# Transformer layer: rotary causal attention, layer norms, capacity-limited top-1 expert routing

A Trainium2 kernel in raw Bass, and a series of changes to it. Each change is traced through the code, then its result is given.

Sixteen sequences pass through a software pipeline: step `s` works on sequences `n` = s + 2 down to `e` = s - 3 at different stages, and ACT, DVE and PE cut each step into 14 slots. DVE builds the rotated Q and K in `rot`; ACT and Pool split it into the bf16 terms `rot_1`, `rot_2` and `rot_3`, which SP writes to the DRAM tensor `plain` and loads back as matmul operands. PE computes scores once for row maxima and once for the exponentials, then the weighted sums, the output projection and the experts. ACT does the exponentials and PSUM copies, Pool fills `v_diag` and finishes the output. Named semaphores count completions per sequence, and `after(eng, name, t, per, k)` waits for t * per + k, clamped at B * per for plain integers and skipped when not positive.

## The inputs

The reference program's inputs, by name, type and shape:

~~~text
L0_attn_x: float32 [16, 256, 128]
L0_attn_wq: float32 [128, 128]
L0_attn_bq: float32 [128]
L0_attn_wk: float32 [128, 128]
L0_attn_bk: float32 [128]
L0_attn_wv: float32 [128, 128]
L0_attn_bv: float32 [128]
L0_attn_wo: float32 [128, 128]
L0_attn_bo: float32 [128]
L0_ffn_wg: float32 [128, 8]
L0_ffn_W: float32 [8, 128, 128]
L0_ffn_b: float32 [8, 128]
~~~

## The kernel

This version passes the check below. Parts that the changes do not touch are left out, as marked.

~~~python
import numpy as np
import concourse.bass as bass
from concourse import mybir
from contextlib import ExitStack
B, S, D = 16, 256, 128
H, HD = 16, 8
E = 8
TOK_TILES = S // 128
CAPACITY = B * S // E
PAIRS, PH = 8, 2
BLK = 64
NBLK = S // BLK
TERMS = 6
Q_PARTS, K_PARTS = ((0, 1, 2), (3, 4), (5,)), ((0, 3, 5), (1, 4), (2,))
SCORE_ROWS = PH * HD * TERMS
MAX_ROWS = 3 * (H // 2)
EPS = 1e-5
NEG = -3.0e9
BIG = float(2.0 ** 100)
SCALE = float(1.0 / np.sqrt(np.float32(HD)))
V_PITCH = 128 + PH * HD
V_ROW = PAIRS * V_PITCH
CHUNKS = [((j,), (2 * h, 2 * h + 1)) for j in range(2) for h in range(4)]
CHUNKS += [((2,), (0, 1, 2, 3)), ((2,), (4, 5, 6, 7)), ((3,), tuple(range(PAIRS)))]
NCH = len(CHUNKS)
B_SLOT, PV_SLOT, SLOTS = 2, 3, NCH + 3
EARLY = 2
CONSTS = {}
# ... lines 29 to 35 left out
NCONST = _layout()
def width(j):
    return S - BLK * j
def group_columns(chunk):
    return sum(width(j) for j in chunk[0])
def columns_of(chunk):
    return group_columns(chunk) * len(chunk[1])
def parts_of(chunk):
    blocks, groups = chunk
    return [(j, g, group_columns(chunk) * i + sum(width(b) for b in blocks[:n]))
            for i, g in enumerate(groups) for n, j in enumerate(blocks)]
def layer_kernel(nc, x, wq, bq, wk, bk, wv, bv, wo, bo, wg, W, b, const, expert_rows, out):
    f32, fr, bf = mybir.dt.float32, mybir.dt.float32r, mybir.dt.bfloat16
    ALU, ACT, AX = mybir.AluOpType, mybir.ActivationFunctionType, mybir.AxisListType
# ... lines 50 to 52 left out
    plain = nc.dram_tensor("plain_parts", shape, bf, kind="Internal").ap()
    with ExitStack() as ctx:
        def sb(name, shape, dt=f32):
            return ctx.enter_context(nc.sbuf_tensor(name, shape, dt))
        def pb(name, shape):
            return ctx.enter_context(nc.psum_tensor(name, shape, f32))
        def sem(name):
            return ctx.enter_context(nc.semaphore(name))
        cst = sb("cst", [128, NCONST])
        def C(name, rows=slice(0, 128)):
            at, w = CONSTS[name]
            return cst[rows, at:at + w]
# ... lines 65 to 72 left out
        PR = 3
# ... lines 74 to 105 left out
        weighted, sums = sb("weighted", [128, S]), sb("sums", [128, S])
        inv_den = sb("inv_den", [128, S])
        attn = sb("attn", [128, S])
        x_res, x_bias = sb("x_res", [128, 2, 128]), sb("x_bias", [128, 2, 128])
# ... lines 110 to 120 left out
        kept, n_kept, gate_kept = sb("kept", [128, 2, E]), sb("n_kept", [128, 2]), sb("gate_kept", [128, 2])
        route = sb("route", [128, S], fr)
        ps_a = [pb(f"ps_a{i}", [128, 512]) for i in range(2)]
        ps_b = [pb(f"ps_b{i}", [128, 512]) for i in range(2)]
        ps_pv = pb("ps_pv", [128, 2, S])
        ps_m = pb("ps_m", [128, 2, 512])
        ps_n = pb("ps_n", [128, 512])
        ps_log = ps_n[:, 0:4 * E].rearrange("p (t w e) -> p t w e", t=2, w=2)
        ps_loc = ps_n[:, 32:32 + 2 * E].rearrange("p (t e) -> p t e", t=2)
        ps_route = ps_n[0:E, 64:64 + S]
        names = []
        names += """w_loaded late_loaded tables_loaded x_loaded res_loaded parts_written
                    aops_loaded0 aops_loaded1 bops_loaded0 bops_loaded1 maxrows_loaded stored""".split()
        names += """start_dve start_pool start_act swapped w_split bias_ps bias_done late_dve late_pe""".split()
        names += """xt_ready xh_done xl_done qk_ready roped rot_done""".split()
        names += """rot1_done rest_done rot2_done rot3_done""".split()
        names += """a_ready a_taken widened parted ex_ready maxrows_done v_ready vrows_done v_done""".split()
        names += """b_ready exp_done pv_ready""".split()
        names += """pv_copied sums_copied den_done normed xb_done y_ready z1_done st1_done mv1_done ve1_done
                    rs1_done x1_done""".split()
        names += """x1t_ready x1h_done x1l_done logits_ready logits_done top_done below_done egate_done gate_sum
                    gate_done rank_done first_done chosen_done seen_done loc_ready route_done nkept_done gk_done
                    moe_ready moe_taken""".split()
        names += """z2_done st2_done mv2_done ve2_done rs2_done out_done""".split()
        s_ = {name: sem(name) for name in names}
        def after(eng, name, t, per=1, k=0):
            n = t * per + k
            if isinstance(n, int):
                n = min(n, B * per)
                if n <= 0:
                    return
            eng.wait_ge(s_[name], n)
        def parts_free(eng, a):
            after(eng, "parts_written", a, PARTS_WRITTEN)
        def of_seq(v, t):
            return v[t] if isinstance(t, int) else v[bass.ds(t, 1)].squeeze(0)
        def diag_block(t, g, j):
            return t[:, g, j, :, :].rearrange("p h r -> p (h r)")
        def diag_rows(t, hl):
            n = HD * TERMS
            return t[n * hl:n * hl + n, :, :, hl, :].rearrange("p g j r -> p (g j) r")
        def head_rows(parts, hl):
            return parts[hl].rearrange("d t g (j r) -> (d t) (g j) r", r=BLK)
        def max_part(i):
            return max_parts[:, :, 0:2 * MAX_ROWS].rearrange("p j (half t m) -> p j half t m", half=2, t=3)[:, :, :, i, :]
        def by_half(t):
            return t[:, :, :].rearrange("p j (half m) -> p j half m", half=2)
        def is_step(s, which):
            return isinstance(s, int) and s == which
        def has(t):
            return not isinstance(t, int) or 0 <= t < B
# ... lines 172 to 178 left out
        def all_steps(eng, step):
            for s in range(-2, 3):
                step(s, s % 2, lambda o: (s + o) // 2)
            with eng.Fori(0, (B - 6) // 2) as u:
                for k in range(2):
                    step(u * 2 + (3 + k), (3 + k) % 2, lambda o: u + (3 + k + o) // 2)
            for s in range(B - 3, B + 2):
                step(s, s % 2, lambda o: (s + o) // 2)
        W_LOADED, LATE_LOADED = 7 * 16, 5 * 16
        PARTS_WRITTEN, OPS_LOADED = 2 * TERMS * 16, (1 + PH) * 16
# ... lines 189 to 203 left out
            def step(s, p, half):
                n, a, b, c, d, e = s + 2, s + 1, s, s - 1, s - 2, s - 3
                q = 1 - p
                if has(n) and not is_step(s, -2):
                    after(sp, "xt_ready", n)
                    sp.dma_start(x_in[:, :, :], of_seq(x_t, n)).then_inc(s_["x_loaded"], 16)
                if has(d):
                    after(sp, "xb_done", d)
                    sp.dma_start(x_res[:, :, :], of_seq(x_t, d)).then_inc(s_["res_loaded"], 16)
                if has(a):
                    def write(src, part, done):
                        after(sp, done, a, 1, 1)
                        sp.nop(nofuse=True)
                        for qk, taus in ((0, Q_PARTS[part]), (1, K_PARTS[part])):
                            for tau in taus:
                                sp.dma_start(of_seq(plain, a)[qk, :, :, tau].rearrange("h d g x -> (h d) (g x)"),
                                             src[:, qk, :]).then_inc(s_["parts_written"], 16)
                    write(rot_1, 0, "rot1_done")
                    write(rot_2, 1, "rot2_done")
                    write(rot_3, 2, "rot3_done")
                    after(sp, "parts_written", a, PARTS_WRITTEN, PARTS_WRITTEN)
                    sp.nop(nofuse=True)
                    qp, kp = of_seq(plain, a)[0], of_seq(plain, a)[1]
                    if is_step(s, -1) or is_step(s, 0):
                        sp.wait_ge(s_["start_pool"], 1 + 2 * a)
                    after(sp, "a_ready", a - 2, NCH, NCH)
                    sp.dma_start(k_plain[q][0:SCORE_ROWS, :, :], kp.rearrange("h d t g x -> (h d t) g x"))\
                        .then_inc(s_[f"aops_loaded{q}"], 16)
                    for hl in range(PH):
                        sp.dma_start(diag_rows(q_diag[q], hl), head_rows(qp, hl)).then_inc(s_[f"aops_loaded{q}"], 16)
                if has(b):
                    if is_step(s, 0) or is_step(s, 1):
                        sp.wait_ge(s_["start_pool"], 2 + 2 * b)
                    after(sp, "pv_ready", b - 2, NCH, NCH)
                    sp.nop(nofuse=True)
                    kp, qp = of_seq(plain, b)[1], of_seq(plain, b)[0]
                    sp.dma_start(q_plain[p][0:SCORE_ROWS, :, :], qp.rearrange("h d t g x -> (h d t) g x"))\
                        .then_inc(s_[f"bops_loaded{p}"], 16)
                    for hl in range(PH):
                        sp.dma_start(diag_rows(k_diag[p], hl), head_rows(kp, hl)).then_inc(s_[f"bops_loaded{p}"], 16)
            all_steps(sp, step)
        @block.gpsimd
        def _(pool):
# ... lines 247 to 252 left out
            def output(e):
                inverse_deviation(mv2, rs2, 2, e)
                after(pool, "rs2_done", e, 1, 1)
                after(pool, "stored", e, 16)
                pool.nop(nofuse=True)
                for t in range(2):
                    last = pool.tensor_scalar(y_out[:, t, :], z2[:, t, :], mv2[:, t, 0:1], rs2[:, t:t + 1],
                                              ALU.subtract, ALU.mult)
                last.then_inc(s_["out_done"], 1)
                after(pool, "out_done", e, 1, 1)
                pool.nop(nofuse=True)
                pool.dma_start(of_seq(out_t, e), y_out[:, :, :]).then_inc(s_["stored"], 16)
            def words(v):
                return v.bitcast(f32)
            pool.memset(minus_half[:, :], -0.5)
            pool.memset(max_parts[:, :, :], 0.0)
            pool.memset(words(q_diag[0][:, :, :, :, :].rearrange("p g j h r -> p (g j h r)")), 0.0)
            pool.memset(words(k_plain[0][:, :, :].rearrange("p g x -> p (g x)")), 0.0).then_inc(s_["start_pool"], 1)
            pool.memset(route_rows[:, :].bitcast(f32), 0.0)
            pool.memset(words(k_diag[0][:, :, :, :, :].rearrange("p g j h r -> p (g j h r)")), 0.0)
            pool.memset(words(q_plain[0][:, :, :].rearrange("p g x -> p (g x)")), 0.0).then_inc(s_["start_pool"], 1)
            def start_late():
                pool.memset(words(q_diag[1][:, :, :, :, :].rearrange("p g j h r -> p (g j h r)")), 0.0)
                pool.memset(words(k_plain[1][:, :, :].rearrange("p g x -> p (g x)")), 0.0).then_inc(s_["start_pool"], 1)
                pool.memset(seen[:, :], 0.0)
                pool.memset(words(k_diag[1][:, :, :, :, :].rearrange("p g j h r -> p (g j h r)")), 0.0)
                pool.memset(words(q_plain[1][:, :, :].rearrange("p g x -> p (g x)")), 0.0).then_inc(s_["start_pool"], 1)
            def step(s, p, half):
                n, a, b, c, d, e = s + 2, s + 1, s, s - 1, s - 2, s - 3
                if has(a):
                    after(pool, "rot1_done", a, 1, 1)
                    parts_free(pool, a)
                    pool.tensor_tensor(rot_rest[:, :, :], rot[:, :, :], rot_1[:, :, :], ALU.subtract)\
                        .then_inc(s_["rest_done"], 1)
                    after(pool, "rest_done", a, 1, 1)
                    pool.nop(nofuse=True)
                    pool.tensor_copy(rot_2[:, :, :], rot_rest[:, :, :]).then_inc(s_["rot2_done"], 1)
                    after(pool, "rot2_done", a, 1, 1)
                    pool.tensor_tensor(rot_3[:, :, :], rot_rest[:, :, :], rot_2[:, :, :], ALU.subtract)\
                        .then_inc(s_["rot3_done"], 1)
                if has(d):
                    after(pool, "res_loaded", d, 16, 16)
                    after(pool, "z1_done", d)
                    if is_step(s, 2):
                        pool.wait_ge(s_["late_dve"], 4)
                    pool.tensor_tensor(x_bias[:, :, :], x_res[:, :, :],
                                       out_bias[:, :].unsqueeze(1).broadcast_to([128, 2, 128]), ALU.add)\
                        .then_inc(s_["xb_done"], 1)
                    inverse_deviation(mv1, rs1, 1, d)
                if is_step(s, -1):
                    start_late()
                if has(b):
                    after(pool, "vrows_done", b, 1, 1)
                    after(pool, "pv_ready", b - 2, NCH, NCH)
                    if has(d):
                        after(pool, "rs1_done", d, 1, 1)
                    if has(a):
                        after(pool, "rot3_done", a, 1, 1)
                    pool.nop(nofuse=True)
                    for jj in range(2):
                        for hl in range(PH):
                            dst = v_diag[p][BLK * hl:BLK * hl + BLK, jj:NBLK:2, :].rearrange("p t (g c) -> p t g c", c=V_PITCH)
                            src = v_rows[BLK * jj:BLK * jj + BLK, :, :].rearrange("p t (g c) -> p t g c", g=PAIRS)
                            last = pool.tensor_copy(dst[:, :, :, HD * hl:HD * hl + HD], src[:, :, :, HD * hl:HD * hl + HD])
                    last.then_inc(s_["v_done"], 1)
                    after(pool, "v_done", b, 1, 1)
                if has(d):
                    after(pool, "loc_ready", d, 1, 1)
                    for t in range(TOK_TILES):
                        pool.tensor_tensor(seen[:, :], seen[:, :], chosen[:, t, :], ALU.add).then_inc(s_["seen_done"], 1)
                        after(pool, "seen_done", d, 2, t + 1)
                if has(e):
                    output(e)
            all_steps(pool, step)
            output(B - 1)
            pool.wait_ge(s_["stored"], 16 * B)
        @block.scalar
        def _(act):
            def mark_heads(p):
                act.wait_ge(s_["tables_loaded"], 16)
                act.wait_ge(s_["start_pool"], 2 + 2 * p)
                rows = slice(SCORE_ROWS, SCORE_ROWS + MAX_ROWS)
                for g in range(PAIRS):
                    at = PH * (g % 4)
                    last = act.activation(k_diag[p][rows, g, :, :, :],
                                          C("max_sel", rows)[:, at:at + PH].unsqueeze(1).unsqueeze(3)
                                          .broadcast_to([MAX_ROWS, NBLK, PH, BLK]), ACT.Copy)
                last.then_inc(s_["start_act"], 1)
            def copy_pairs(to, at):
                act.activation(to[0:64, :], ps_pv[64 * at:64 * at + 64, 0, :], ACT.Copy)
                return act.activation(to[64:128, :], ps_pv[64 - 64 * at:128 - 64 * at, 1, :], ACT.Copy)
            act.wait_ge(s_["start_dve"], 1)
            act.activation(v_diag[1][:, :, :], zero[:, :].unsqueeze(2).broadcast_to([128, NBLK, V_ROW]), ACT.Copy)\
                .then_inc(s_["start_act"], 1)
            def step(s, p, half):
                n, a, b, c, d = s + 2, s + 1, s, s - 1, s - 2
                for slot in range(SLOTS):
                    k = slot - B_SLOT
                    if has(c) and 0 <= k < NCH:
                        cols = columns_of(CHUNKS[k])
                        after(act, "b_ready", c, NCH, k + 1)
                        after(act, "pv_ready", c, NCH, k + 1 - PR)
                        act.activation(probs[:, k % PR, 0:cols], ps_b[k % 2][:, 0:cols], ACT.Exp, scale=SCALE)\
                            .then_inc(s_["exp_done"], 1)
                    if slot == 0 and has(d):
                        copy_pairs(weighted, 0).then_inc(s_["pv_copied"], 1)
                    if slot == 7 and has(d):
                        after(act, "x1t_ready", d, 1, 1)
                        act.activation(x1t_hi[:, :], ps_n[:, 0:S], ACT.Copy).then_inc(s_["x1h_done"], 1)
                    if slot == 7 and has(n):
                        after(act, "xt_ready", n, 1, 1)
                        after(act, "v_ready", n - 2, 1, 1)
                        act.activation(xt_hi[p][:, :], ps_m[:, 1, 0:S], ACT.Copy).then_inc(s_["xh_done"], 1)
                    if slot == 8 and has(b):
                        after(act, "v_ready", b, 1, 1)
                        after(act, "v_done", b)
                        act.activation(v_rows[:, :, :], ps_m[:, 0, 0:256].rearrange("p (t c) -> p t c", t=2), ACT.Copy)\
                            .then_inc(s_["vrows_done"], 1)
                    if slot == 1 and has(a):
                        after(act, "rot_done", a, 1, 1)
                        parts_free(act, a)
                        act.activation(rot_1[:, :, :], rot[:, :, :], ACT.Copy).then_inc(s_["rot1_done"], 1)
                    if slot == 6 and (is_step(s, -1) or is_step(s, 0)):
                        mark_heads(a)
                    if slot == 11 and has(b):
                        after(act, "ex_ready", b, 1, 1)
                        after(act, "maxrows_loaded", b, 2 * 16)
                        for jj in range(2):
                            last = act.activation(max_rows[:, :].rearrange("m (i jj r) -> m jj i r", i=2, jj=2)[:, jj],
                                                  ps_n[64 * jj:64 * jj + 2 * MAX_ROWS, 0:2 * BLK]
                                                  .rearrange("m (i r) -> m i r", i=2), ACT.Copy)
                        last.then_inc(s_["maxrows_done"], 1)
                        after(act, "maxrows_done", b, 1, 1)
                        after(act, "pv_ready", b - 2, NCH, NCH)
                        for half_at in range(2):
                            act.dma_start(q_plain[p][SCORE_ROWS:SCORE_ROWS + MAX_ROWS, 4 * half_at:4 * half_at + 4, :],
                                          max_rows[MAX_ROWS * half_at:MAX_ROWS * half_at + MAX_ROWS, :].unsqueeze(1)
                                          .broadcast_to([MAX_ROWS, 4, S])).then_inc(s_["maxrows_loaded"], 16)
                    if slot == 13 and has(c):
                        after(act, "pv_ready", c, NCH, NCH)
                        after(act, "normed", c)
                        copy_pairs(sums, 1).then_inc(s_["sums_copied"], 1)
                    if slot == 10 and has(d):
                        after(act, "below_done", d, 1, 1)
                        act.activation(e_gate[:, :, :], below[:, :, :], ACT.Exp).then_inc(s_["egate_done"], 1)
            all_steps(act, step)
        @block.vector
        def _(dve):
            dve.memset(zero[:, :], 0.0).then_inc(s_["start_dve"], 1)
            dve.memset(one[:, :], 1.0)
            dve.memset(v_diag[0][:, :, :], 0.0).then_inc(s_["start_dve"], 1)
            dve.wait_ge(s_["w_loaded"], W_LOADED)
# ... lines 405 to 410 left out
            def as_drawn(v):
                return v.rearrange("p (g h d) -> p g h d", g=PAIRS, h=PH)
            def group_last(v):
                return v.rearrange("p (h d g) -> p g h d", g=PAIRS, h=PH)
# ... lines 415 to 427 left out
            dve.wait_ge(s_["bias_ps"], 1)
            dve.tensor_copy(bias_cols[:, :], ps_n[:, 0:5]).then_inc(s_["bias_done"], 1)
            dve.wait_ge(s_["bias_done"], 1)
            def start_late():
                dve.tensor_copy(bv_wide[:, :], bias_cols[:, 4:5].broadcast_to([128, 128])).then_inc(s_["late_dve"], 1)
                dve.wait_ge(s_["late_pe"], 1)
                turned_w = ps_m[:, :, :].rearrange("p a (e f) -> p (a e) f", e=4)
                dve.tensor_copy(we_hi[:, :, :], turned_w).then_inc(s_["late_dve"], 1)
                dve.wait_ge(s_["late_dve"], 2)
                dve.tensor_tensor(we_lo[:, :, :], turned_w, we_hi[:, :, :].bitcast(f32), ALU.subtract)\
                    .then_inc(s_["late_dve"], 1)
                dve.wait_ge(s_["late_pe"], 2)
                dve.tensor_copy(out_bias[:, :], ps_n[:, 0:128]).then_inc(s_["late_dve"], 1)
                dve.tensor_copy(ident_bf[:, :], C("ident"))
                dve.tensor_copy(mask_a_bf[:, :], C("mask_a"))
                dve.tensor_copy(mask_b_bf[:, :], C("mask_b"))
                dve.tensor_copy(stacked_bf[:, :], C("stacked"))
                dve.tensor_copy(before_bf[:, :], C("before"))
                dve.memset(ones_bf[:, :], 1.0)
                dve.memset(route[:, :].bitcast(f32), 1.0)
                dve.wait_ge(s_["late_loaded"], LATE_LOADED)
                dve.tensor_copy(wg_parts[:, 0, :], wg_in[:, :])
                dve.wait_ge(s_["start_pool"], 2)
                dve.tensor_copy(route_rows[0:E, :], rows_in[:, :])
                dve.tensor_copy(route_rows[32:33, :], b_row[:, :]).then_inc(s_["late_dve"], 1)
                dve.wait_ge(s_["late_dve"], 5)
                dve.tensor_tensor(route_rows[64:65, :], b_row[:, :], route_rows[32:33, :].bitcast(f32), ALU.subtract)
                dve.tensor_tensor(wg_parts[:, 1, :], wg_in[:, :], wg_parts[:, 0, :].bitcast(f32), ALU.subtract)\
                    .then_inc(s_["late_dve"], 1)
                dve.wait_ge(s_["start_dve"], 2)
                dve.wait_ge(s_["start_act"], 1)
                for p in range(2):
                    wide = v_diag[p][:, :, :].rearrange("p t (g c) -> p t g c", c=V_PITCH)
                    ones_of = C("head_cols").unsqueeze(1).unsqueeze(1).broadcast_to([128, NBLK, 4, PH * HD])
                    dve.tensor_copy(wide[:, :, 0:4, 64:80], ones_of)
                    last = dve.tensor_copy(wide[:, :, 3:7, 80:96], ones_of)
                last.then_inc(s_["late_dve"], 1)
            def norm_stats(z, st, mv, n, d):
                after(dve, f"z{n}_done", d, 1, 1)
                for t in range(2):
                    dve.bn_stats(st[:, t, :], z[:, t, :]).then_inc(s_[f"st{n}_done"], 1)
                for t in range(2):
                    after(dve, f"st{n}_done", d, 2, t + 1)
                    dve.nop(nofuse=True)
                    dve.bn_aggr(mv[:, t, :], st[:, t, :]).then_inc(s_[f"mv{n}_done"], 1)
            def add_experts(e):
                after(dve, "out_done", e)
                for t in range(2):
                    after(dve, "moe_taken", e, 2, t + 1)
                    after(dve, "gk_done", e, 1, 1)
                    last = dve.scalar_tensor_tensor(out=z2[:, t, :], in0=y_sel[:, t, :], scalar=gate_kept[:, t:t + 1],
                                                    in1=x1[:, t, :], op0=ALU.mult, op1=ALU.add)
                last.then_inc(s_["z2_done"], 1)
            def select(d, t):
                after(dve, "moe_ready", d, 2, t + 1)
                dve.tensor_reduce(y_sel[:, t, :], ps_m[:, :, :].rearrange("p a (e f) -> p f (a e)", e=4),
                                  AX.X, ALU.max).then_inc(s_["moe_taken"], 1)
            def step(s, p, half):
                n, a, b, c, d, e = s + 2, s + 1, s, s - 1, s - 2, s - 3
                for slot in range(SLOTS):
                    t, k = maxima_at(slot, a, b)
                    if t is not None:
                        after(dve, "a_ready", t, NCH, k + 1)
                        if k == 0:
                            after(dve, "widened", t)
                        blocks, groups = CHUNKS[k]
                        scores = ps_a[k % 2][:, 0:columns_of(CHUNKS[k])].rearrange("p (g x) -> p g x", g=len(groups))
                        col = 0
                        for j in blocks:
                            last = dve.tensor_reduce(row_max[:, NBLK - 1 - j, groups[0]:groups[-1] + 1],
                                                     scores[:, :, col:col + width(j)], AX.X, ALU.max)
                            col += width(j)
                        last.then_inc(s_["a_taken"], 1)
                    if slot in (12, 13) and has(d):
                        select(d, slot - 12)
                    if slot in (1, 2) and has(d):
                        after(dve, "sums_copied", d, 1, 1)
                        half_cols = slice(128 * (slot - 1), 128 * slot)
                        dve.reciprocal(inv_den[:, half_cols], sums[:, half_cols]).then_inc(s_["den_done"], 1)
                    if slot == 2 and has(d):
                        after(dve, "pv_copied", d, 1, 1)
                        after(dve, "y_ready", d)
                        after(dve, "den_done", d, 2, 2)
                        dve.tensor_tensor(attn[:, :], weighted[:, :], inv_den[:, :], ALU.mult).then_inc(s_["normed"], 1)
                    if slot == 3 and has(e):
                        add_experts(e)
                    if slot == 4 and has(d):
                        after(dve, "y_ready", d, 1, 1)
                        after(dve, "xb_done", d, 1, 1)
                        dve.tensor_tensor(z1[:, :, :], ps_n[:, 0:2 * 128].rearrange("p (t f) -> p t f", t=2),
                                          x_bias[:, :, :], ALU.add).then_inc(s_["z1_done"], 1)
                        norm_stats(z1, st1, mv1, 1, d)
                    if slot == 5 and has(d):
                        after(dve, "rs1_done", d, 1, 1)
                        for t in range(2):
                            dve.tensor_scalar(x1[:, t, :], z1[:, t, :], mv1[:, t, 0:1], rs1[:, t:t + 1],
                                              ALU.subtract, ALU.mult).then_inc(s_["x1_done"], 1)
                    if slot == 11 and has(e):
                        norm_stats(z2, st2, mv2, 2, e)
                    if slot == 7 and has(d):
                        after(dve, "x1h_done", d, 1, 1)
                        dve.tensor_tensor(x1t_lo[:, :], ps_n[:, 0:S], x1t_hi[:, :].bitcast(f32), ALU.subtract)\
                            .then_inc(s_["x1l_done"], 1)
                    if slot == 8 and has(n):
# ... lines 532 to 534 left out
                    if slot == 9 and has(b):
# ... lines 536 to 541 left out
                        after(dve, "widened", b, 1, 1)
                        dve.tensor_copy(max_part(0), by_half(max_wide)).then_inc(s_["parted"], 1)
                        after(dve, "parted", b, 4, 1)
                        dve.tensor_tensor(by_half(max_rest), by_half(max_wide), max_part(0), ALU.subtract)\
                            .then_inc(s_["parted"], 1)
                        after(dve, "parted", b, 4, 2)
                        dve.tensor_copy(max_part(1), by_half(max_rest)).then_inc(s_["parted"], 1)
                        after(dve, "parted", b, 4, 3)
                        dve.tensor_tensor(max_part(2), by_half(max_rest), max_part(1), ALU.subtract)\
                            .then_inc(s_["parted"], 1)
                    if slot == 9 and has(d):
                        after(dve, "logits_ready", d, 1, 1)
# ... lines 554 to 558 left out
                        dve.tensor_tensor(below[:, :, :], logits[:, :, :], top[:, :].unsqueeze(2).broadcast_to([128, 2, E]),
                                          ALU.subtract).then_inc(s_["below_done"], 1)
                        after(dve, "below_done", d, 1, 1)
                        dve.scalar_tensor_tensor(out=rank[:, :, :], in0=below[:, :, :], scalar=0.0,
# ... lines 563 to 572 left out
                    if slot == 10 and has(d):
                        after(dve, "egate_done", d, 1, 1)
                        dve.tensor_reduce(e_sum[:, :], e_gate[:, :, :], AX.X, ALU.add).then_inc(s_["gate_sum"], 1)
                        after(dve, "gate_sum", d, 1, 1)
                        dve.reciprocal(gate[:, :], e_sum[:, :]).then_inc(s_["gate_done"], 1)
                        after(dve, "loc_ready", d, 1, 1)
                        dve.tensor_scalar(route[0:E, :], ps_route, -1.0, BIG, ALU.add, ALU.mult)
                        dve.scalar_tensor_tensor(out=kept[:, :, :], in0=ps_loc, scalar=float(CAPACITY),
                                                 in1=chosen_f[:, :, :], op0=ALU.is_lt, op1=ALU.mult)\
                            .then_inc(s_["route_done"], 1)
                        after(dve, "route_done", d, 1, 1)
                        dve.tensor_reduce(n_kept[:, :], kept[:, :, :], AX.X, ALU.add).then_inc(s_["nkept_done"], 1)
                        after(dve, "nkept_done", d, 1, 1)
                        dve.tensor_tensor(gate_kept[:, :], n_kept[:, :], gate[:, :], ALU.mult).then_inc(s_["gk_done"], 1)
                    if slot == 10 and has(n):
# ... lines 588 to 593 left out
                                                            scalar=bias_cols[:, 2 * i + 1:2 * i + 2], in1=C("sin"),
                                                            op0=ALU.add, op1=ALU.mult)
                        last.then_inc(s_["roped"], 1)
                        after(dve, "roped", n, 1, 1)
                        after(dve, "rot3_done", n)
                        dve.tensor_tensor(rot[:, :, :], rot_c[:, :, :], rot_s[:, :, :], ALU.add).then_inc(s_["rot_done"], 1)
                    if slot == 10 and is_step(s, -2):
                        start_late()
            all_steps(dve, step)
            add_experts(B - 1)
            norm_stats(z2, st2, mv2, 2, B - 1)
        @block.tensor
        def _(pe):
            pe.wait_ge(s_["swapped"], 2)
            for i in range(5):
                row = bias_turned[0:1, i, :] if i < 4 else bias_rows[0:1, 4, :]
                mm = pe.matmul(ps_n[:, i:i + 1], row, one[0:1, 0:1], start=(i == 0), stop=True,
                               skip_group_check=True)
            mm.then_inc(s_["bias_ps"], 1)
            pe.wait_ge(s_["bias_done"], 1)
            pe.wait_ge(s_["tables_loaded"], 16)
            def start_late():
                pe.wait_ge(s_["late_loaded"], LATE_LOADED)
                pe.wait_ge(s_["roped"], 1)
                for e in range(E):
                    mm = pe.transpose(ps_m[:, e // 4, 128 * (e % 4):128 * (e % 4) + 128], w_exp[:, e, :], C("ident"))
                mm.then_inc(s_["late_pe"], 1)
                pe.wait_ge(s_["late_dve"], 1)
                pe.matmul(ps_n[:, 0:128], bv_wide[:, :], wo_in[:, :], start=True, stop=False)
                pe.matmul(ps_n[:, 0:128], one[0:1, :], bias_rows[0:1, 5, :], start=False, stop=True).then_inc(s_["late_pe"], 1)
                pe.wait_ge(s_["late_dve"], 4)
            def three(out, st, mv, start, stop):
# ... lines 626 to 628 left out
                return pe.matmul(out, sl, mh, start=False, stop=stop, skip_group_check=True)
            def experts(d, n, t):
                if t == 0:
                    if has(n):
                        after(pe, "roped", n, 1, 1)
                    else:
                        after(pe, "vrows_done", d + 2, 1, 1)
                else:
                    after(pe, "moe_taken", d, 2, 1)
                for h in range(2):
                    o = ps_m[:, h, :].rearrange("p (e f) -> p e f", e=4)
                    tok = slice(128 * t, 128 * t + 128)
                    three(o, (x1t_hi[:, tok], x1t_lo[:, tok]), (we_hi[:, 4 * h:4 * h + 4, :], we_lo[:, 4 * h:4 * h + 4, :]),
                          True, False)
                    if h == 0:
                        after(pe, "route_done", d, 1, 1)
                    mm = pe.matmul(ps_m[:, h, :], route[:, tok], route_rows[:, 512 * h:512 * h + 512],
                                   start=False, stop=True, skip_group_check=True)
                mm.then_inc(s_["moe_ready"], 1)
            def masks(dst, chunk, rows, at_end):
                blocks, groups = chunk
                at = width(blocks[0]) - BLK if at_end else 0
                v = dst[:, 0:columns_of(chunk)].rearrange("p (g x) -> p g x", g=len(groups))[:, :, at:at + BLK]
                rows = rows[:, :].unsqueeze(1).broadcast_to([128, len(groups), BLK])
                return pe.matmul(v, ident_bf[:, :], rows, start=False, stop=True, skip_group_check=True)
            def step(s, p, half):
                n, a, b, c, d = s + 2, s + 1, s, s - 1, s - 2
                q = 1 - p
                for slot in range(SLOTS):
                    k = slot - B_SLOT
                    if has(c) and 0 <= k < NCH:
# ... lines 660 to 665 left out
                        for i, (j, g, col) in enumerate(parts_of(CHUNKS[k])):
                            pe.matmul(ps_b[k % 2][:, col:col + width(j)], diag_block(k_diag[q], g, j),
                                      q_plain[q][:, g, BLK * j:S], start=(i == 0), stop=False, skip_group_check=True)
                        masks(ps_b[k % 2], CHUNKS[k], mask_b_bf, False).then_inc(s_["b_ready"], 1)
                    t, k = maxima_at(slot, a, b)
                    if t is not None:
                        at = p if t is b else q
                        if k == 0:
                            after(pe, f"aops_loaded{at}", half(0 if t is b else 1), OPS_LOADED, OPS_LOADED)
                        after(pe, "a_taken", t, NCH, max(k - 1, 0))
                        for i, (j, g, col) in enumerate(parts_of(CHUNKS[k])):
                            pe.matmul(ps_a[k % 2][:, col:col + width(j)], diag_block(q_diag[at], g, NBLK - 1 - j),
                                      k_plain[at][:, g, 0:width(j)], start=(i == 0), stop=False, skip_group_check=True)
                        masks(ps_a[k % 2], CHUNKS[k], mask_a_bf, True).then_inc(s_["a_ready"], 1)
                    if slot == 13 and has(d):
                        experts(d, n, 1)
                    if slot == 11 and has(b):
                        after(pe, "parted", b, 4, 4)
                        if has(d):
                            after(pe, "route_done", d, 1, 1)
                        for i in range(NBLK // 2):
                            mm = pe.matmul(ps_n[:, BLK * i:BLK * i + BLK],
                                           max_parts[:, 2 * i:2 * i + 2, :].rearrange("p i m -> p (i m)"), stacked_bf[:, :],
                                           start=(i == 0), stop=True, skip_group_check=True)
                        mm.then_inc(s_["ex_ready"], 1)
                    if slot == 12 and has(d):
                        experts(d, n, 0)
                    k = slot - PV_SLOT
                    if has(c) and 0 <= k < NCH:
                        after(pe, "exp_done", c, NCH, k + 1)
                        if k == 0:
                            after(pe, "v_done", c, 1, 1)
                            after(pe, "pv_copied", c)
                        for j, g, col in parts_of(CHUNKS[k]):
                            mm = pe.matmul(ps_pv[:, g // 4, BLK * j:S], v_diag[q][:, j, 128 * g:128 * g + 128],
                                           probs[:, k % PR, col:col + width(j)], start=(j == 0 and g == 0),
                                           stop=(k == NCH - 1), skip_group_check=True)
                        mm.then_inc(s_["pv_ready"], 1)
                    if slot == 4 and has(d):
                        after(pe, "normed", d, 1, 1)
                        after(pe, "maxrows_done", b)
                        for t in range(2):
                            mm = pe.matmul(ps_n[:, 128 * t:128 * t + 128], attn[:, 128 * t:128 * t + 128], wo_in[:, :],
                                           start=(t == 0), stop=True, skip_group_check=True)
                        mm.then_inc(s_["y_ready"], 1)
                    if slot == 7 and has(d):
                        after(pe, "x1_done", d, 2, 2)
                        for t in range(2):
                            mm = pe.transpose(ps_n[:, 128 * t:128 * t + 128], x1[:, t, :], C("ident"))
                        mm.then_inc(s_["x1t_ready"], 1)
                    if slot == 6 and has(b):
                        after(pe, "moe_taken", d - 1, 2, 2)
                        for t in range(2):
                            tok = slice(128 * t, 128 * t + 128)
                            mm = three(ps_m[:, 0, tok], (xt_hi[p][:, tok], xt_lo[p][:, tok]),
                                       (w_hi[:, 4, :], w_lo[:, 4, :]), t == 0, t == 1)
                        mm.then_inc(s_["v_ready"], 1)
                    if slot == 6 and has(n):
                        after(pe, "x_loaded", n, 16, 16)
                        after(pe, "moe_taken", d - 1, 2, 2)
                        for t in range(2):
                            mm = pe.transpose(ps_m[:, 1, 128 * t:128 * t + 128], x_in[:, t, :], C("ident"))
                        mm.then_inc(s_["xt_ready"], 1)
                    if slot == 9 and has(n):
                        after(pe, "xl_done", n, 1, 1)
# ... lines 731 to 734 left out
                        for i in range(2):
                            for o in range(2):
                                mm = three(ps_m[:, o, S * i:S * i + S], (w_hi[:, 2 * i + o, :], w_lo[:, 2 * i + o, :]),
                                           (xt_hi[p][:, :], xt_lo[p][:, :]), i == 0, i == 1)
                        mm.then_inc(s_["qk_ready"], 1)
                    if slot == 10 and is_step(s, -2):
                        start_late()
                    if slot == 11 and is_step(s, -1):
                        pe.wait_ge(s_["late_dve"], 7)
                    if slot == 8 and has(d):
                        after(pe, "x1l_done", d, 1, 1)
                        for t in range(2):
                            for i, xa in enumerate((x1t_hi, x1t_lo)):
                                mm = pe.matmul(ps_log[:, t], xa[:, 128 * t:128 * t + 128], wg_parts[:, :, :],
                                               start=(t == 0 and i == 0), stop=(i == 1), skip_group_check=True)
                        mm.then_inc(s_["logits_ready"], 1)
                    if slot == 10 and has(d):
                        after(pe, "chosen_done", d, 1, 1)
# ... lines 753 to 758 left out
                        for t in range(2):
                            mm = pe.transpose(ps_route[:, 128 * t:128 * t + 128], chosen_f[:, t, :], C("ident"))
                        mm.then_inc(s_["loc_ready"], 1)
            all_steps(pe, step)
def constants():
    c = np.zeros((128, NCONST), np.float32)
    def put(name, v, rows=slice(0, 128)):
        at, w = CONSTS[name]
        c[rows, at:at + w] = v
# ... lines 768 to 786 left out
_INS = ['L0_attn_x', 'L0_attn_wq', 'L0_attn_bq', 'L0_attn_wk', 'L0_attn_bk', 'L0_attn_wv', 'L0_attn_bv', 'L0_attn_wo',
        'L0_attn_bo', 'L0_ffn_wg', 'L0_ffn_W', 'L0_ffn_b']
def kernel(**inputs):
# ... lines 790 to 800 left out
    for name, a in arrays.items():
        args.append(nc.dram_tensor(name, a.shape, _mybir.dt.from_np(a.dtype), kind="ExternalInput").ap())
    args.append(nc.dram_tensor("out_0_dram", (B, S, D), _mybir.dt.float32, kind="ExternalOutput").ap())
# ... lines 804 to 807 left out
~~~

## The check

Each version is built for the chip and then run in the instruction-level simulator with its race detector on. The run must end, and the outputs must be finite and agree with the reference within bounds. A version can fail by a data race (a PSUM bank conflict among them), a semaphore race, a deadlock, NaN or inf, wrong values, a read of memory that it has not written, or a refusal by the build. The simulator fills memory that was never written with NaN and refuses most reads of bytes that still belong to an earlier tile.

## Change 1, to the kernel above

~~~diff
--- before.py
+++ after.py
@@ -279,17 +279,6 @@
                 pool.memset(words(q_plain[1][:, :, :].rearrange("p g x -> p (g x)")), 0.0).then_inc(s_["start_pool"], 1)
             def step(s, p, half):
                 n, a, b, c, d, e = s + 2, s + 1, s, s - 1, s - 2, s - 3
-                if has(a):
-                    after(pool, "rot1_done", a, 1, 1)
-                    parts_free(pool, a)
-                    pool.tensor_tensor(rot_rest[:, :, :], rot[:, :, :], rot_1[:, :, :], ALU.subtract)\
-                        .then_inc(s_["rest_done"], 1)
-                    after(pool, "rest_done", a, 1, 1)
-                    pool.nop(nofuse=True)
-                    pool.tensor_copy(rot_2[:, :, :], rot_rest[:, :, :]).then_inc(s_["rot2_done"], 1)
-                    after(pool, "rot2_done", a, 1, 1)
-                    pool.tensor_tensor(rot_3[:, :, :], rot_rest[:, :, :], rot_2[:, :, :], ALU.subtract)\
-                        .then_inc(s_["rot3_done"], 1)
                 if has(d):
                     after(pool, "res_loaded", d, 16, 16)
                     after(pool, "z1_done", d)
@@ -306,8 +295,6 @@
                     after(pool, "pv_ready", b - 2, NCH, NCH)
                     if has(d):
                         after(pool, "rs1_done", d, 1, 1)
-                    if has(a):
-                        after(pool, "rot3_done", a, 1, 1)
                     pool.nop(nofuse=True)
                     for jj in range(2):
                         for hl in range(PH):
@@ -321,6 +308,17 @@
                     for t in range(TOK_TILES):
                         pool.tensor_tensor(seen[:, :], seen[:, :], chosen[:, t, :], ALU.add).then_inc(s_["seen_done"], 1)
                         after(pool, "seen_done", d, 2, t + 1)
+                if has(n):
+                    after(pool, "rot1_done", n, 1, 1)
+                    parts_free(pool, n)
+                    pool.tensor_tensor(rot_rest[:, :, :], rot[:, :, :], rot_1[:, :, :], ALU.subtract)\
+                        .then_inc(s_["rest_done"], 1)
+                    after(pool, "rest_done", n, 1, 1)
+                    pool.nop(nofuse=True)
+                    pool.tensor_copy(rot_2[:, :, :], rot_rest[:, :, :]).then_inc(s_["rot2_done"], 1)
+                    after(pool, "rot2_done", n, 1, 1)
+                    pool.tensor_tensor(rot_3[:, :, :], rot_rest[:, :, :], rot_2[:, :, :], ALU.subtract)\
+                        .then_inc(s_["rot3_done"], 1)
                 if has(e):
                     output(e)
             all_steps(pool, step)
@@ -368,10 +366,6 @@
                         after(act, "v_done", b)
                         act.activation(v_rows[:, :, :], ps_m[:, 0, 0:256].rearrange("p (t c) -> p t c", t=2), ACT.Copy)\
                             .then_inc(s_["vrows_done"], 1)
-                    if slot == 1 and has(a):
-                        after(act, "rot_done", a, 1, 1)
-                        parts_free(act, a)
-                        act.activation(rot_1[:, :, :], rot[:, :, :], ACT.Copy).then_inc(s_["rot1_done"], 1)
                     if slot == 6 and (is_step(s, -1) or is_step(s, 0)):
                         mark_heads(a)
                     if slot == 11 and has(b):
@@ -392,6 +386,10 @@
                         after(act, "pv_ready", c, NCH, NCH)
                         after(act, "normed", c)
                         copy_pairs(sums, 1).then_inc(s_["sums_copied"], 1)
+                    if slot == 11 and has(n):
+                        after(act, "rot_done", n, 1, 1)
+                        parts_free(act, n)
+                        act.activation(rot_1[:, :, :], rot[:, :, :], ACT.Copy).then_inc(s_["rot1_done"], 1)
                     if slot == 10 and has(d):
                         after(act, "below_done", d, 1, 1)
                         act.activation(e_gate[:, :, :], below[:, :, :], ACT.Exp).then_inc(s_["egate_done"], 1)
~~~

The change moves the `rot_1` copy and Pool's split into `rot_2` and `rot_3` one step earlier, indexed by `n`, and removes Pool's `rot3_done` wait before the `v_diag` copies. Two things are to be checked: whether `parts_written` orders the DMA reads of `rot_1`, `rot_2` and `rot_3` before their next writes, and whether the `v_diag` copies depend on nothing that the `rot3_done` wait ordered.

`write` issues 12 DMAs per sequence, each adding 16, which makes `PARTS_WRITTEN` = 192. `parts_free` at `n` waits for n * 192, every DMA of sequences 0 to n - 1. It stands before ACT's `rot_1` copy and before Pool's `rot_rest`, behind which `rot_2` and `rot_3` are written. The first place holds.

Step -1 now ends with Pool's subtraction into `rot_3` for n = 1, over 128 partitions; its completion is `rot3_done` = 2. Step 0 goes on to the `v_diag[0]` copies. There `pv_ready` for b - 2 asks for nothing, `has(d)` is false, and `vrows_done` >= 1 reports ACT's copy of sequence 0's V rows. None of these waits for `rot_3`.

The Trainium skill (GPSIMD Engine Reference) states that a Q7 core starts the next Pool instruction as soon as its own share is finished. With jj = 0 and hl = 1 the copy carries `v_rows` partitions 0-15 to `v_diag` partitions 64-79, so core 0 writes there while core 4 may still be writing those partitions of `rot_3`.

Verdict: it fails with a data race.

Result: the version failed with a data race.

~~~text
RaceCondition: Serialization hazard (Pool instruction with Q7 core 4 writing SBUF partitions 64-79 then Pool instruction with Q7 core 0 writing SBUF partitions 64-79): the earlier instruction is Pool instruction #23 and engine Pool is only synchronized with Pool instructions through #22 when the current instruction issues; two Q7 cores both reading, or both writing, the same 16 SBUF partitions at the same time can corrupt data and hang the Pool engine (seen on trn2 hardware). Make the Pool engine wait for the earlier instruction's completion before it issues the current one.
Earlier instruction:
I-532 :  PL TensorTensor wait:S[rot2_done]>=2 out=[dt.bfloat16@rot_3_set:[[512, 128], [1, 512]]] in=[dt.float32@rot_rest_set:[[512, 128], [1, 512]], dt.bfloat16@rot_2_set:[[512, 128], [1, 512]]] op=AluOpType.subtract  update:S[rot3_done]++1
[cut]
~~~

## Change 2, to the kernel above

~~~diff
--- before.py
+++ after.py
@@ -279,17 +279,6 @@
                 pool.memset(words(q_plain[1][:, :, :].rearrange("p g x -> p (g x)")), 0.0).then_inc(s_["start_pool"], 1)
             def step(s, p, half):
                 n, a, b, c, d, e = s + 2, s + 1, s, s - 1, s - 2, s - 3
-                if has(a):
-                    after(pool, "rot1_done", a, 1, 1)
-                    parts_free(pool, a)
-                    pool.tensor_tensor(rot_rest[:, :, :], rot[:, :, :], rot_1[:, :, :], ALU.subtract)\
-                        .then_inc(s_["rest_done"], 1)
-                    after(pool, "rest_done", a, 1, 1)
-                    pool.nop(nofuse=True)
-                    pool.tensor_copy(rot_2[:, :, :], rot_rest[:, :, :]).then_inc(s_["rot2_done"], 1)
-                    after(pool, "rot2_done", a, 1, 1)
-                    pool.tensor_tensor(rot_3[:, :, :], rot_rest[:, :, :], rot_2[:, :, :], ALU.subtract)\
-                        .then_inc(s_["rot3_done"], 1)
                 if has(d):
                     after(pool, "res_loaded", d, 16, 16)
                     after(pool, "z1_done", d)
@@ -321,6 +310,17 @@
                     for t in range(TOK_TILES):
                         pool.tensor_tensor(seen[:, :], seen[:, :], chosen[:, t, :], ALU.add).then_inc(s_["seen_done"], 1)
                         after(pool, "seen_done", d, 2, t + 1)
+                if has(n):
+                    after(pool, "rot1_done", n, 1, 1)
+                    parts_free(pool, n)
+                    pool.tensor_tensor(rot_rest[:, :, :], rot[:, :, :], rot_1[:, :, :], ALU.subtract)\
+                        .then_inc(s_["rest_done"], 1)
+                    after(pool, "rest_done", n, 1, 1)
+                    pool.nop(nofuse=True)
+                    pool.tensor_copy(rot_2[:, :, :], rot_rest[:, :, :]).then_inc(s_["rot2_done"], 1)
+                    after(pool, "rot2_done", n, 1, 1)
+                    pool.tensor_tensor(rot_3[:, :, :], rot_rest[:, :, :], rot_2[:, :, :], ALU.subtract)\
+                        .then_inc(s_["rot3_done"], 1)
                 if has(e):
                     output(e)
             all_steps(pool, step)
@@ -368,10 +368,6 @@
                         after(act, "v_done", b)
                         act.activation(v_rows[:, :, :], ps_m[:, 0, 0:256].rearrange("p (t c) -> p t c", t=2), ACT.Copy)\
                             .then_inc(s_["vrows_done"], 1)
-                    if slot == 1 and has(a):
-                        after(act, "rot_done", a, 1, 1)
-                        parts_free(act, a)
-                        act.activation(rot_1[:, :, :], rot[:, :, :], ACT.Copy).then_inc(s_["rot1_done"], 1)
                     if slot == 6 and (is_step(s, -1) or is_step(s, 0)):
                         mark_heads(a)
                     if slot == 11 and has(b):
@@ -392,6 +388,10 @@
                         after(act, "pv_ready", c, NCH, NCH)
                         after(act, "normed", c)
                         copy_pairs(sums, 1).then_inc(s_["sums_copied"], 1)
+                    if slot == 11 and has(n):
+                        after(act, "rot_done", n, 1, 1)
+                        parts_free(act, n)
+                        act.activation(rot_1[:, :, :], rot[:, :, :], ACT.Copy).then_inc(s_["rot1_done"], 1)
                     if slot == 10 and has(d):
                         after(act, "below_done", d, 1, 1)
                         act.activation(e_gate[:, :, :], below[:, :, :], ACT.Exp).then_inc(s_["egate_done"], 1)
~~~

The change moves the `rot_1` copy to slot 11 and Pool's split to after the `seen` additions, both indexed by `n`, and keeps Pool's `rot3_done` wait before the `v_diag` copies. Two things are to be checked: whether Pool's wait on `rot1_done` for `n` closes no cycle of waits, and whether `parts_free` at `n` keeps `rot_1`, `rot_2` and `rot_3` until their DMAs finish.

Pool's wait for `rot1_done` >= n + 1 now stands near the end of its step. ACT's slot 11 copy waits for `rot_done` from DVE's slot 10 and for the DMAs of `a`. DVE's add into `rot` asks for `rot3_done` >= n, and SP's DMAs ask for a + 1 of each done count; ACT and Pool issued that work in the previous step. The `xb_done`, `rs1_done`, `v_done` and `seen_done` work precedes the split, and `output(e)` behind it feeds `out_done`, which DVE needs only in `add_experts` of the next sequence, after this step. No wait leads back to Pool's, so no cycle closes.

Each sequence has 12 DMAs of 16, or 192. SP cannot issue sequence n's DMAs before `rot1_done` reaches n + 1, so n * 192 means all earlier ones have landed. ACT waits for it before `rot_1`, Pool before `rot_rest`, `rot_2` and `rot_3`.

The kept `after(pool, "rot3_done", a, 1, 1)` names the split that the previous step issued, so the partition-shifting `v_diag` copies start with it complete.

Verdict: it passes the check.

Result: the version passed the check.

## Change 3, on top of change 2

~~~diff
--- before.py
+++ after.py
@@ -295,8 +295,6 @@
                     after(pool, "pv_ready", b - 2, NCH, NCH)
                     if has(d):
                         after(pool, "rs1_done", d, 1, 1)
-                    if has(a):
-                        after(pool, "rot3_done", a, 1, 1)
                     pool.nop(nofuse=True)
                     for jj in range(2):
                         for hl in range(PH):
@@ -368,6 +366,10 @@
                         after(act, "v_done", b)
                         act.activation(v_rows[:, :, :], ps_m[:, 0, 0:256].rearrange("p (t c) -> p t c", t=2), ACT.Copy)\
                             .then_inc(s_["vrows_done"], 1)
+                    if slot == 1 and has(a):
+                        after(act, "rot_done", a, 1, 1)
+                        parts_free(act, a)
+                        act.activation(rot_1[:, :, :], rot[:, :, :], ACT.Copy).then_inc(s_["rot1_done"], 1)
                     if slot == 6 and (is_step(s, -1) or is_step(s, 0)):
                         mark_heads(a)
                     if slot == 11 and has(b):
~~~

The change removes Pool's `rot3_done` wait before the `v_diag` copies and adds a scalar-engine `rot_1` copy for `a` at slot 1, beside the one for `n` at slot 11. Two things are to be checked: whether the `v_diag` copies need no ordering from `rot3_done`, and whether `rot1_done` and `parts_written` order every `rot_1` write against the reads by Pool and the DMAs.

In the version it starts from, Pool's split for `n` stands near the end of the step. Step -1 therefore issues `rot_3` for n = 1, and step 0 follows with the `v_diag[0]` copies. There `has(d)` is false, and `vrows_done` >= 1 says nothing of `rot3_done` = 2. The copy with jj = 0 and hl = 1 moves partitions 0-15 to 64-79, which another Q7 core may still be writing for `rot_3`. The copies did need that wait.

`rot_1` for sequence 0 is written at slot 11 of step -2 and again at slot 1 of step -1, ACT's next instruction. Both copies wait for `rot_done` >= 1, already reached for the second, and `parts_free` at 0 returns without a wait. ACT never waits for `rot1_done`, and consecutive ACTIVATEs overlap, so the two writes of `rot_1` are unordered.

This fault is met first: the `v_diag[0]` copies need `vrows_done`, which ACT gives at slot 8 of step 0. The extra increment also lets `rot1_done` reach 2 without sequence 1's `rot_1`.

Verdict: it fails with a data race.

Result: the version failed with a data race.

~~~text
RaceCondition: Single-core race (core 0)
WRITE(rot_1) without proper synchronization with prior op WRITE(rot_1) which is Activation instruction #3, but this WRITE is only synchronized with Activation instructions through #2.
Prior Instruction I-934 : ACT Activation wait:S[rot_done]>=1 out=[dt.bfloat16@rot_1_set:[[512, 128], [1, 512]]] in=[dt.float32@rot_set:[[512, 128], [1, 512]], 0, 1, 0] func=ActivationFunctionType.Copy  update:S[rot1_done]++1
Current Instruction I-936 : ACT Activation wait:S[rot_done]>=1 out=[dt.bfloat16@rot_1_set:[[512, 128], [1, 512]]] in=[dt.float32@rot_set:[[512, 128], [1, 512]], 0, 1, 0] func=ActivationFunctionType.Copy  update:S[rot1_done]++1
~~~

## Change 4, on top of change 2

~~~diff
--- before.py
+++ after.py
@@ -295,8 +295,7 @@
                     after(pool, "pv_ready", b - 2, NCH, NCH)
                     if has(d):
                         after(pool, "rs1_done", d, 1, 1)
-                    if has(a):
-                        after(pool, "rot3_done", a, 1, 1)
+                    after(pool, "rot3_done", b + 1, 1, 1)
                     pool.nop(nofuse=True)
                     for jj in range(2):
                         for hl in range(PH):
~~~

The change replaces Pool's conditional wait on `rot3_done` for `a`, ahead of the `v_diag` copies, with an unconditional one for `b + 1`. Two things are to be checked: whether the `rot_3` split that the target counts stands ahead of this wait in Pool's program at every step, and whether the target that `after` clamps at the last sequence is a count `rot3_done` reaches.

Sequence n is split in step n - 2, so sequence b + 1 is split in step b - 1, ahead of the `v_diag` copies that step b issues. The target is (b + 1) + 1 = b + 2. Step 0 asks for 2, and the splits of steps -2 and -1 give 1 and 2. The looped steps 3 to 12 ask for 5 to 14, and step 14 asks for 16, the count of step 13's split. In each case the counted instruction already stands earlier in Pool's program, so the wait is for a completion that needs nothing from the copies.

`after` clamps integer targets at B * per = 16. Step 15 computes 17 and waits for 16. `has(n)` is true in steps -2 to 13, which is 16 splits of one increment each, so `rot3_done` reaches 16 and steps 14 and 15 add none. The symbolic targets are not clamped, but they end at 14.

Since `a` equals b + 1, every step up to 14 keeps its old target, and the copies that shift partitions still start after `rot_3`.

Verdict: it passes the check.

Result: the version passed the check.

## Change 5, on top of change 4

~~~diff
--- before.py
+++ after.py
@@ -367,6 +367,10 @@
                         after(act, "v_done", b)
                         act.activation(v_rows[:, :, :], ps_m[:, 0, 0:256].rearrange("p (t c) -> p t c", t=2), ACT.Copy)\
                             .then_inc(s_["vrows_done"], 1)
+                    if slot == 1 and has(a):
+                        after(act, "rot_done", a, 1, 1)
+                        parts_free(act, a)
+                        act.activation(rot_1[:, :, :], rot[:, :, :], ACT.Copy).then_inc(s_["rot1_done"], 1)
                     if slot == 6 and (is_step(s, -1) or is_step(s, 0)):
                         mark_heads(a)
                     if slot == 11 and has(b):
~~~

The change adds a scalar-engine activation at slot 1 that copies `rot` to `rot_1` for `a` and increments `rot1_done`, beside the existing one for `n` at slot 11. Two things are to be checked: whether each `rot1_done` target implies that its own sequence's `rot_1` is written, and whether no `rot_1` write overlaps the `plain` DMAs or Pool's subtraction that read it.

Each sequence t now raises `rot1_done` twice: at slot 11 of step t - 2, and at slot 1 of step t - 1. Pool and SP still wait for t + 1. For t = 1 the target is 2, and sequence 0's second copy at slot 1 of step -1 supplies it, ten slots before sequence 1's `rot_1` is copied at slot 11. The target no longer implies that sequence's data.

The added copy waits for `rot_done` >= a + 1 and for a * 192 on `parts_written`, which counts the DMAs of sequences before `a` and none of its own. For a = 0 both are empty or met: `rot_done` >= 1 was already required by the slot 11 copy of step -2, and `parts_free` at 0 returns at once.

That slot 11 copy is the instruction directly ahead on ACT, and it too writes the whole of `rot_1`. No ACT wait names `rot1_done`, and consecutive ACTIVATEs overlap, so write and write are unordered. SP's reads need the first copy complete, so this pair is met before any overlap with a DMA.

Verdict: it fails with a data race.

Result: the version failed with a data race.

~~~text
RaceCondition: Single-core race (core 0)
WRITE(rot_1) without proper synchronization with prior op WRITE(rot_1) which is Activation instruction #3, but this WRITE is only synchronized with Activation instructions through #2.
Prior Instruction I-942 : ACT Activation wait:S[rot_done]>=1 out=[dt.bfloat16@rot_1_set:[[512, 128], [1, 512]]] in=[dt.float32@rot_set:[[512, 128], [1, 512]], 0, 1, 0] func=ActivationFunctionType.Copy  update:S[rot1_done]++1
Current Instruction I-944 : ACT Activation wait:S[rot_done]>=1 out=[dt.bfloat16@rot_1_set:[[512, 128], [1, 512]]] in=[dt.float32@rot_set:[[512, 128], [1, 512]], 0, 1, 0] func=ActivationFunctionType.Copy  update:S[rot1_done]++1
~~~

## Change 6, on top of change 4

~~~diff
--- before.py
+++ after.py
@@ -127,6 +127,7 @@
         ps_n = pb("ps_n", [128, 512])
         ps_log = ps_n[:, 0:4 * E].rearrange("p (t w e) -> p t w e", t=2, w=2)
         ps_loc = ps_n[:, 32:32 + 2 * E].rearrange("p (t e) -> p t e", t=2)
+        ps_max = ps_n[:, 64 + S:64 + S + 2 * BLK]
         ps_route = ps_n[0:E, 64:64 + S]
         names = []
         names += """w_loaded late_loaded tables_loaded x_loaded res_loaded parts_written
@@ -353,8 +354,6 @@
                         after(act, "pv_ready", c, NCH, k + 1 - PR)
                         act.activation(probs[:, k % PR, 0:cols], ps_b[k % 2][:, 0:cols], ACT.Exp, scale=SCALE)\
                             .then_inc(s_["exp_done"], 1)
-                    if slot == 0 and has(d):
-                        copy_pairs(weighted, 0).then_inc(s_["pv_copied"], 1)
                     if slot == 7 and has(d):
                         after(act, "x1t_ready", d, 1, 1)
                         act.activation(x1t_hi[:, :], ps_n[:, 0:S], ACT.Copy).then_inc(s_["x1h_done"], 1)
@@ -374,7 +373,7 @@
                         after(act, "maxrows_loaded", b, 2 * 16)
                         for jj in range(2):
                             last = act.activation(max_rows[:, :].rearrange("m (i jj r) -> m jj i r", i=2, jj=2)[:, jj],
-                                                  ps_n[64 * jj:64 * jj + 2 * MAX_ROWS, 0:2 * BLK]
+                                                  ps_max[64 * jj:64 * jj + 2 * MAX_ROWS, :]
                                                   .rearrange("m (i r) -> m i r", i=2), ACT.Copy)
                         last.then_inc(s_["maxrows_done"], 1)
                         after(act, "maxrows_done", b, 1, 1)
@@ -387,6 +386,7 @@
                         after(act, "pv_ready", c, NCH, NCH)
                         after(act, "normed", c)
                         copy_pairs(sums, 1).then_inc(s_["sums_copied"], 1)
+                        copy_pairs(weighted, 0).then_inc(s_["pv_copied"], 1)
                     if slot == 11 and has(n):
                         after(act, "rot_done", n, 1, 1)
                         parts_free(act, n)
@@ -497,16 +497,18 @@
                                                      scores[:, :, col:col + width(j)], AX.X, ALU.max)
                             col += width(j)
                         last.then_inc(s_["a_taken"], 1)
-                    if slot in (12, 13) and has(d):
-                        select(d, slot - 12)
-                    if slot in (1, 2) and has(d):
-                        after(dve, "sums_copied", d, 1, 1)
-                        half_cols = slice(128 * (slot - 1), 128 * slot)
-                        dve.reciprocal(inv_den[:, half_cols], sums[:, half_cols]).then_inc(s_["den_done"], 1)
-                    if slot == 2 and has(d):
-                        after(dve, "pv_copied", d, 1, 1)
-                        after(dve, "y_ready", d)
-                        after(dve, "den_done", d, 2, 2)
+                    if slot == 12 and has(d):
+                        select(d, 0)
+                    if slot == 1 and has(e):
+                        select(e, 1)
+                    if slot == 13 and has(c):
+                        after(dve, "sums_copied", c, 1, 1)
+                        for half_at in range(2):
+                            half_cols = slice(128 * half_at, 128 * half_at + 128)
+                            dve.reciprocal(inv_den[:, half_cols], sums[:, half_cols]).then_inc(s_["den_done"], 1)
+                        after(dve, "pv_copied", c, 1, 1)
+                        after(dve, "y_ready", c)
+                        after(dve, "den_done", c, 2, 2)
                         dve.tensor_tensor(attn[:, :], weighted[:, :], inv_den[:, :], ALU.mult).then_inc(s_["normed"], 1)
                     if slot == 3 and has(e):
                         add_experts(e)
@@ -599,6 +601,7 @@
                     if slot == 10 and is_step(s, -2):
                         start_late()
             all_steps(dve, step)
+            select(B - 1, 1)
             add_experts(B - 1)
             norm_stats(z2, st2, mv2, 2, B - 1)
         @block.tensor
@@ -676,14 +679,10 @@
                             pe.matmul(ps_a[k % 2][:, col:col + width(j)], diag_block(q_diag[at], g, NBLK - 1 - j),
                                       k_plain[at][:, g, 0:width(j)], start=(i == 0), stop=False, skip_group_check=True)
                         masks(ps_a[k % 2], CHUNKS[k], mask_a_bf, True).then_inc(s_["a_ready"], 1)
-                    if slot == 13 and has(d):
-                        experts(d, n, 1)
                     if slot == 11 and has(b):
                         after(pe, "parted", b, 4, 4)
-                        if has(d):
-                            after(pe, "route_done", d, 1, 1)
                         for i in range(NBLK // 2):
-                            mm = pe.matmul(ps_n[:, BLK * i:BLK * i + BLK],
+                            mm = pe.matmul(ps_max[:, BLK * i:BLK * i + BLK],
                                            max_parts[:, 2 * i:2 * i + 2, :].rearrange("p i m -> p (i m)"), stacked_bf[:, :],
                                            start=(i == 0), stop=True, skip_group_check=True)
                         mm.then_inc(s_["ex_ready"], 1)
@@ -700,6 +699,8 @@
                                            probs[:, k % PR, col:col + width(j)], start=(j == 0 and g == 0),
                                            stop=(k == NCH - 1), skip_group_check=True)
                         mm.then_inc(s_["pv_ready"], 1)
+                    if slot == 13 and has(d):
+                        experts(d, n, 1)
                     if slot == 4 and has(d):
                         after(pe, "normed", d, 1, 1)
                         after(pe, "maxrows_done", b)
~~~

The change gives the maxima columns `ps_max` in `ps_n`, drops their `route_done` wait, normalises at slot 13, and defers the second `select` to the next step. Two things are to be checked: whether the `ps_max` matmuls are ordered against DVE's reads of `ps_route` and `ps_loc` in that bank, and whether every later `ps_m` write follows the deferred `select`.

`ps_n` is [128, 512] in float32, 2048 bytes a partition, so one bank; `ps_max` is its columns 320 to 447. In step 2 (d = 0, b = 2) PE's slot 10 transposes give `loc_ready`, and DVE's slot 10 then reads `ps_route` on partitions 0-7 and `ps_loc` on all 128. PE's slot 11 matmuls write `ps_max` on 128 partitions after `parted` >= 12 alone. DVE raises that in slot 9, ahead of its slot 10 reads, whose end is `route_done`. Nothing holds PE behind them.

Separate columns do not help: the Trainium skill (PSUM — Partial Sum Buffer) states that two engines on one bank and quadrant at once collide, whatever the bytes. PE's write and DVE's read of `ps_route` share the quadrant of partitions 0-31.

The deferred `select(e, 1)` brings `moe_taken` to 2e + 2. PE's slot 6 writes wait for (d - 1) * 2 + 2, the same number. In steps 16 and 17, which lack slot 6 writes, slot 7's `x1_done` wait puts `experts` behind DVE's slot 5. That place holds.

Verdict: it fails with a data race.

Result: the version failed with a data race.

~~~text
PsumBankConflict: PSUM bank conflict (core 0): DVE READ(ps_n) and the earlier PE WRITE(ps_n) both use PSUM bank 7, partitions 0-31, and nothing orders them: the earlier instruction is PE instruction #376 and engine DVE is only synchronized with PE instructions through #369. Two engines may not access one 2048-byte PSUM bank within the same 32-partition quadrant at the same time, reads included and whether or not their bytes overlap (here partitions 0-127 on PE and 0-7 on DVE): the bank is one single-ported RAM per partition and the hardware does not arbitrate. On trn2 the NEFF runs to completion and NRT reports TRAINIUM_NC_ERROR_TYPE_PSUM_COLLISION (NRT_EXEC_COMPLETED_WITH_ERR, code 1004), a colliding read can return corrupted data and a colliding Activation or DVE write is mostly dropped; measured for every pairing of a PE write, an Activation read or write and a DVE read or write in one block, clean across quadrants and across banks. Order the two with a semaphore wait, or put them on different banks. (neuron-cc's scheduler fences such pairs, in a pass concourse does not run; Tile serializes the accesses to each PSUM bank.)
[cut]
~~~
